# A change to a kernel

A Trainium2 kernel in raw Bass. Each change is traced through the code before it is run; then its result is given, and at the end why.

## The inputs

From the reference program:

~~~python
kernel_name = 'mk_sandwich_d1_jaxref_r4_19b08c'
~~~

The reference program's inputs, by name, type and shape:

~~~text
L0_attn_x: float32 [1, 2048, 512]
L0_attn_Wq: float32 [512, 512]
L0_attn_Wk: float32 [512, 512]
L0_attn_Wv: float32 [512, 512]
L0_attn_Wo: float32 [512, 512]
L0_attn_Wbeta: float32 [512, 16]
L0_attn_ln_w: float32 [16, 32]
L0_attn_ln_b: float32 [16, 32]
L0_attn_Wg1: float32 [512, 32]
L0_attn_Wg2: float32 [32, 512]
L0_attn_norm_w: float32 [512]
L0_ffn_gate_w: float32 [512, 1536]
L0_ffn_up_w: float32 [512, 1536]
L0_ffn_down_w: float32 [1536, 512]
L0_ffn_gate_scale: float32 [1536]
L0_ffn_up_scale: float32 [1536]
L0_ffn_down_scale: float32 [512]
~~~

## The kernel

This version passes the check below. Parts that the changes do not touch are left out, as marked.

~~~python
from contextlib import ExitStack
import numpy as np
import concourse.bass as bass
from concourse import mybir
F32 = mybir.dt.float32
F32R = mybir.dt.float32r
I32 = mybir.dt.int32
ALU = mybir.AluOpType
ACT = mybir.ActivationFunctionType
AX_X = mybir.AxisListType.X
P = 128
T, D = 2048, 512
H, DH = 16, 32
CH = 16
DG = 32
I = 1536
NT = T // P
NC = P // CH
KD = D // P
MI = I // P
RM = 2
NR = MI // RM
PAIR = 2 * P
KAPPA = float(DH) ** 0.5
# ... lines 25 to 31 stand in the diff
C_CHM = C_TRI + 64
C_ROW = C_CHM + 64
C_GPM = C_ROW + 8
C_HM = C_GPM + 2
C_NH = C_HM + 4
C_ONE = C_NH + 16
C_CEN = C_ONE + 16
NCONST = C_CEN + P
class Steps:
    def __init__(self, sem, names):
        self.sem, self.names, self.next = sem, names.split(), 0
    def one(self, name):
        assert self.names[self.next] == name, (name, self.names[self.next])
        self.next = (self.next + 1) % len(self.names)
        return self.sem, 1
    def at(self, name, n):
        return len(self.names) * n + self.names.index(name) + 1
class Each:
    def __init__(self, sem, stage, names):
        self.sems = {name: sem(f"{stage}_{name}") for name in names.split()}
# ... lines 52 to 55 left out
def begun(n):
    return not isinstance(n, int) or n >= 0
def build(nc, x, wq, wk, wv, wo, wbeta, wg1, wg2, norm_w, ln_w, ln_b, gate_w, up_w, down_w,
          gate_s, up_s, down_s, ln_wf, ln_bf, consts, out):
    ctx = ExitStack()
    with ctx:
        def sb(name, cols, dt=F32, rows=P):
            return ctx.enter_context(nc.sbuf_tensor(name, [rows, cols], dt))
        def sem(name):
            return ctx.enter_context(nc.semaphore(name))
        Wq, Wk, Wv, Wo = (sb(n, KD * D) for n in ("Wq", "Wk", "Wv", "Wo"))
        Wg1, Wb = sb("Wg1", KD * DG), sb("Wb", KD * H)
        Wg2 = sb("Wg2", D, rows=DG)
        GW, UW, DW = (sb(n, KD * I, F32R) for n in ("GW", "UW", "DW"))
        nw, nwK, gs, us = sb("nw", KD), sb("nwK", KD), sb("gs", MI), sb("us", MI)
        ds = sb("ds", D)
# ... lines 72 to 76 left out
        xt, xnT = sb("xt", D), sb("xnT", D)
        xn = dv = rT = sb("xn_dv_rT", D)
        qtok = kn = thT = sb("q_kn_th", D)
# ... lines 80 to 82 left out
        qT, qR, thR = ([sb(f"{n}{s}", D) for s in range(2)] for n in ("qT", "qR", "thR"))
        rR, kR = sb("rR", D), sb("kR", D)
        BDk = [sb(f"BDk{s}", 2 * NC * 2 * 64) for s in range(2)]
        BDq = sb("BDq", 2 * NC * 2 * 64)
        BDkR = sb("BDkR", NC * P)
# ... lines 88 to 99 left out
        qhR = [sb(f"qhR{s}", D) for s in range(2)]
        x1 = [sb(f"x1{n}", D) for n in range(4)]
        o1, o2 = sb("o1", D), sb("o2", D)
        ogT = o1
        xh, xl = sb("xh", KD * PAIR, F32R), sb("xl", KD * PAIR, F32R)
        fh, fl = sb("fh", D, F32R), sb("fl", D, F32R)
        f = sb("f", D)
        yb = [sb(f"yb{k}", D) for k in range(2)]
        xn2 = [sb(f"xn2{s}", D) for s in range(2)]
        norms = ("p", "a", "f", "y0", "y1")
        st_one, st_two = sb("st_one", 6), sb("st_two", 6)
        st = {n: st_two if n in ("f", "y1") else st_one for n in ("p", "a", "f", "y0", "y1")}
        mv = {n: sb(f"mv_{n}", 2) for n in norms}
        ve = {n: sb(f"ve_{n}", 1) for n in norms}
        rs = {n: sb(f"rs_{n}", 1) for n in norms}
        nm = {n: sb(f"nm_{n}", 1) for n in norms}
        nb = {n: sb(f"nb_{n}", 1) for n in norms}
# ... lines 117 to 124 stand in the diff
        kq, KH, pads = KAv[:, :, 0:CH], KAv[:, :, CH:48], KAv[:, :, 48:50]
        QH = bank[1]
        PA, G, U4, Y = bank[2:4], bank[4], bank[5], bank[6:8]
# ... lines 128 to 134 stand in the diff
        s_early = sem("s_early")
        s_x = sem("s_x")
        s_xr, s_out = ([sem(f"{n}{k}") for k in range(4)] for n in ("s_xr", "s_out"))
        norm_v = Steps(sem("norm_v"), "stats mv")
        norm_g = Steps(sem("norm_g"), "nm ve rs nb")
        norm_a = Steps(sem("norm_a"), "xn")
        prep_v = Each(sem, "prep_v", "kss qR kn d kR bx rR em er eM thR")
        prep_a = Each(sem, "prep_a", "xnT q ksq qT g1 beta BDk rT th")
        prep_t = Each(sem, "prep_t", "xnT q k qT v kT2 kT1 g1 beta dT gate cen brow")
        root_g = Steps(sem("root_g"), "kse rk")
        prep_g = Each(sem, "prep_g", "qb b1")
        diag_a = Steps(sem("diag_a"), "q0 q1")
        kdiag_a = Steps(sem("kdiag_a"), "k0 k1 k2 k3")
        chunk_a = Steps(sem("chunk_a"), "q")
        scan_t = Steps(sem("scan_t"), "kh upd qs qa")
        scan_v = Steps(sem("scan_v"), "bn p m at u g0 g1 s0 s1 t0 t1 vx S")
# ... lines 151 to 156 left out
        tail_v = Steps(sem("tail_v"), "as aa x1 fs fa")
# ... lines 158 to 172 left out
        def rows(t):
            return t[:, :].rearrange("p (m e) -> p m e", e=DH)
        def heads(t):
            return t[:, :].rearrange("p (h e) -> p h e", e=DH)
        def wide(t, n=DH):
# ... lines 178 to 183 left out
        def chunk_cols(t, j):
            return t[:, :].rearrange("p (gh j e) -> p gh j e", gh=2, e=DH)[:, :, j, :]
# ... lines 186 to 192 left out
            return t + 2 < NT, t + 1 < NT, t < NT, 0 <= t - 1 < NT, 0 <= t - 2 < NT
        def rounds(t, s, h):
            plan = [(h - 2, 5), (h - 1, 0), (h - 1, 1)] if s else [(h - 2, 2), (h - 2, 3), (h - 2, 4)]
            return {n: p for n, p in enumerate(plan) if is_pair(p[0])}
        def left_over(t, s, h):
            p, r = (h - 2, 4) if s else (h - 2, 1)
            return [(p, r)] if is_pair(p) else []
        def half_done(t, s, h):
            p, r = (h - 2, 3) if s else (h - 2, 0)
            return [(p, r)] if is_pair(p) else []
        def low(p, r):
            if r % 3 == 2:
                return low_v.sem, low_v.at("fl", 2 * p + r // 3)
            return low_g.sem, low_g.at("fl", 4 * p + (r // 3 * 2 + r % 3))
        def is_pair(p):
# ... lines 208 to 234 stand in the diff
            sp.dma_start(xt[:, :], x_t[0]).then_inc(s_x, 16)
            sp.dma_start(cst[:, :], consts).then_inc(s_const, 16)
            matrix(Wk, wk, s_wk)
            matrix(Wg1, wg1, s_early)
            matrix(Wb, wbeta, s_early)
            matrix(Wv, wv, s_wv)
            for dst, src in ((Wg2, wg2), (nw, norm_w), (wR, ln_w), (bR, ln_b), (wF, ln_wf), (bF, ln_bf)):
                sp.dma_start(dst[:, :], src).then_inc(s_small, 16)
            matrix(Wq, wq, s_wq)
# ... lines 244 to 250 stand in the diff
            sp.dma_start(ds[:, :], down_s.partition_broadcast(P)).then_inc(s_late, 16)
            def body(t, s, h):
                norm, prep, scan, post, tail = live(t)
                if norm:
                    sp.wait_ge(norm_a.sem, norm_a.at("xn", t + 1))
                    sp.dma_start(xt[:, :], x_t[t + 2]).then_inc(s_x, 16)
                if tail:
# ... lines 258 to 271 stand in the diff
                    sp.wait_ge(fin_v.sem, fin_v.at(f"out{k}", p))
                    sp.dma_start(out_t[n], x1[n % 4][:, :]).then_inc(s_out[n % 4], 16)
            timeline(body, lambda: None)
            for n in range(4):
                sp.wait_ge(s_out[n], 16 * NT // 4)
        @block.tensor
        def _(pe):
            mm = nc.tensor.matmul
            def proj(dst, W, n, blocks=range(KD)):
                for k in blocks:
                    ins = mm(dst, xnT[:, k * P:(k + 1) * P], W[:, k * n:(k + 1) * n], start=(k == 0), stop=(k == KD - 1))
                return ins
            def turn(dst, src, one):
                for g in range(4):
                    ins = nc.tensor.transpose(dst[:, g * P:(g + 1) * P], src[:, g * P:(g + 1) * P], ident)
# ... lines 287 to 292 left out
            def prep_q(t):
                pe.wait_ge(*prep_a.at("xnT", t))
                proj(PA[0][:, :], Wq, D).then_inc(*prep_t.one("q"))
# ... lines 296 to 306 left out
            def prep_k(t):
                pe.wait_ge(*prep_a.at("q", t))
                if begun(t - 3):
                    pe.wait_ge(tail_v.sem, tail_v.at("x1", t - 3))
                proj(PA[0][:, :], Wk, D).then_inc(*prep_t.one("k"))
            def prep_qT(t):
                turn(PA[1], qtok, prep_t.one("qT"))
            def prep_vv(t):
                pe.wait_ge(*prep_v.at("qR", t))
                proj(PA[1][:, :], Wv, D).then_inc(*prep_t.one("v"))
# ... lines 317 to 334 left out
            def read_state(n, j, s):
                c = NC * n + j
# ... lines 337 to 341 left out
                for gh in range(2):
                    for gp in range(2):
                        ins = mm(KAv[gp * 64:(gp + 1) * 64, gh, 0:48], bdk(s)[:, gh * NC + j, gp, :],
                                 SQv[c % 2][:, 2 * gh + gp, :], start=True, stop=True, skip_group_check=True)
                ins.then_inc(*scan_t.one("kh"))
            def write_state(n, j, s):
                c = NC * n + j
# ... lines 349 to 362 left out
                for gh in range(2):
                    for gp in range(2):
                        ins = mm(QH[gp * 64:(gp + 1) * 64, gh * DH:(gh + 1) * DH], bdq[:, j // 4, 2 * gp + gh, j % 4, :],
                                 S[c % 2][:, 2 * gh + gp, :], start=(gh == 0), stop=False, skip_group_check=True)
                ins.then_inc(*scan_t.one("qs"))
                for gh in range(2):
                    for gp in range(2):
                        p = slice(gp * 64, (gp + 1) * 64)
                        v = slice((2 * gh + gp) * DH, (2 * gh + gp + 1) * DH)
                        ins = mm(QH[p, gh * DH:(gh + 1) * DH], atb[p, gh, :], VX[p, v],
                                 start=False, stop=True, skip_group_check=True)
                ins.then_inc(*scan_t.one("qa"))
            def post_wo(n):
# ... lines 376 to 378 left out
                if not isinstance(n, int) or n + 2 < NT:
                    pe.wait_ge(*prep_a.at("th", n + 2))
                else:
                    if begun(n - 1):
                        pe.wait_ge(tail_v.sem, tail_v.at("x1", n - 1))
                for g in range(4):
                    ins = mm(PA[1][:, :], ogT[:, g * P:(g + 1) * P], Wo[:, g * D:(g + 1) * D], start=(g == 0), stop=(g == 3))
                ins.then_inc(*tail_t.one("wo"))
            def pair_xT(p):
                pe.wait_ge(tail_a.sem, tail_a.at("xf", 2 * p + 1))
                if begun(NR * p - 1):
                    pe.wait_ge(ffn_a.sem, ffn_a.at("silu", NR * p - 1))
                turn(G, xn2[0], pair_t.one("xT0"))
                if begun(NR * p - 1):
                    pe.wait_ge(ffn_v.sem, ffn_v.at("f", NR * p - 1))
                turn(U4, xn2[1], pair_t.one("xT1"))
            def ffn_up(W, b, p, r, q):
                m = RM * r + q
                for part in (xh, xl):
                    for k in range(KD):
                        ins = mm(b[:, q * PAIR:(q + 1) * PAIR], W[:, k * I + m * P:k * I + (m + 1) * P],
                                 part[:, k * PAIR:(k + 1) * PAIR], start=(part is xh and k == 0),
# ... lines 401 to 409 stand in the diff
                for q in range(RM):
                    ins = ffn_up(GW, G, p, r, q)
                ins.then_inc(*ffn_t.one("g"))
            def ffn_u(p, r, q):
                if q == 0 and begun(NR * p + (r - 1)):
                    pe.wait_ge(ffn_v.sem, ffn_v.at("f", NR * p + (r - 1)))
                ins = ffn_up(UW, U4, p, r, q)
                if q == RM - 1:
                    ins.then_inc(*ffn_t.one("u"))
# ... lines 419 to 426 stand in the diff
                    m = RM * r + q
                    for part in (fh, fl):
                        ins = mm(Y[k][:, :], part[:, q * PAIR + k * P:q * PAIR + (k + 1) * P], DW[:, m * D:(m + 1) * D],
                                 start=(m == 0 and part is fh), stop=(m == MI - 1 and part is fl))
                if k == 1:
                    ins.then_inc(*down_t.one("dn"))
            def body(t, s, h):
                norm, prep, scan, post, tail = live(t)
                o = 1 - s
                ffn = rounds(t, s, h)
                for j in range(NC):
                    if scan:
                        read_state(t, j, s)
                    if j == 0:
                        for p, r in half_done(t, s, h):
# ... lines 442 to 499 left out
                    if scan:
                        write_state(t, j, s)
            def prologue():
# ... lines 503 to 507 left out
                proj(PA[1][:, :], Wk, D).then_inc(*prep_t.one("k"))
# ... lines 509 to 515 left out
                proj(Y[1][:, :], Wv, D).then_inc(*prep_t.one("v"))
                pe.wait_ge(s_wq, 16)
                proj(G[:, :], Wq, D, (0, 1))
# ... lines 519 to 523 left out
                proj(G[:, :], Wq, D, (2, 3)).then_inc(*prep_t.one("q"))
# ... lines 525 to 535 left out
                pe.wait_ge(s_mask, 2)
            timeline(body, prologue)
        @block.scalar
        def _(act):
            fn = nc.scalar.activation
            def copy(dst, src, one):
                fn(dst, src, ACT.Copy).then_inc(*one)
# ... lines 543 to 547 left out
            def prep_q(t):
# ... lines 549 to 551 left out
                fn(qtok[:, :], PA[0][:, :], ACT.Silu).then_inc(*prep_a.one("q"))
            def prep_g1(t):
# ... lines 554 to 559 left out
                fn(bt[:, :], PA[0][:, P:P + H], ACT.Tanh, scale=0.5).then_inc(*prep_a.one("beta"))
            def prep_ksq(t):
# ... lines 562 to 564 left out
                fn(dv[:, :], PA[0][:, :], ACT.Square).then_inc(*prep_a.one("ksq"))
            def prep_qT(t, s, b=PA[1]):
                act.wait_ge(*prep_t.at("qT", t))
                for a in range(2):
                    for gp in range(2):
                        ins = fn(qT[s][64 * a:64 * a + 64, 256 * gp:256 * gp + 256],
                                 b[64 * gp:64 * gp + 64, 256 * a:256 * a + 256], ACT.Copy)
                ins.then_inc(*prep_a.one("qT"))
            def prep_BDk(t, s, a):
                if a == 0:
                    act.wait_ge(*prep_t.at("kT1", t))
                    if begun(NC * (t - 1) - 1):
                        act.wait_ge(scan_t.sem, scan_t.at("kh", NC * (t - 1) - 1))
                for h in (2 * a, 2 * a + 1):
                    q = slice(32 * h, 32 * h + 32)
                    for gp in range(2):
                        p = 64 * gp + 32 * (h % 2)
                        ins = fn(bdk(s)[q, :, gp, own(h)],
# ... lines 583 to 585 left out
            def diag_k(t, two):
                act.wait_ge(*prep_v.at("kR", t))
                last = NC * t + 2 * two - 3
# ... lines 589 to 592 left out
                for h in range(4):
                    ins = fn(bdkr[:, :, place, h * DH:(h + 1) * DH],
                             kR[:, :].rearrange("p (gh j e) -> p gh j e", gh=2, e=DH)[:, :, js], ACT.Identity,
                             scale=cst[:, C_HM + h:C_HM + h + 1])
                ins.then_inc(*kdiag_a.one(f"k{two}"))
            def prep_rT(t):
                act.wait_ge(*prep_t.at("dT", t))
                for m in range(4):
                    ins = fn(rT[:, m * P:(m + 1) * P], PA[0][:, m * P:(m + 1) * P], ACT.Identity,
                             scale=wF[:, m:m + 1], bias=wbF[:, m:m + 1])
                ins.then_inc(*prep_a.one("rT"))
            def prep_th(t):
                act.wait_ge(*prep_t.at("gate", t))
                fn(thT[:, :], PA[1][:, :], ACT.Tanh, scale=0.5).then_inc(*prep_a.one("th"))
            def diag_q(n, half, s):
                act.wait_ge(*prep_a.at("qT", n))
                if begun(NC * (n - 1) + 4 * half + 3):
                    act.wait_ge(scan_t.sem, scan_t.at("qs", NC * (n - 1) + 4 * half + 3))
                for h in range(4):
                    q = slice(32 * h, 32 * h + 32)
                    ins = fn(bdq[q, half, :, :, own(h)],
                             qT[s][q, :].rearrange("p (g f j c) -> p f g j c", g=4, f=2, j=4)[:, half], ACT.Copy)
                ins.then_inc(*diag_a.one(f"q{half}"))
            def chunk_q(n, j, s):
                if j == 0:
                    act.wait_ge(*prep_a.at("qT", n))
                fn(SQ[j % 2][:, :].rearrange("p (gh gp e) -> p gh gp e", gh=2, gp=2)[:, :, :, 0:CH],
                   qT[s][:, :].rearrange("p (gp gh j c) -> p j gh gp c", gp=2, gh=2, c=CH)[:, j], ACT.Copy)\
                    .then_inc(*chunk_a.one("q"))
            def take_qh(n, j, s):
                act.wait_ge(scan_t.sem, scan_t.at("qa", NC * n + j))
                if j == 0:
                    if begun(n - 2):
                        act.wait_ge(post_v.sem, post_v.at("n", n - 2))
                fn(chunk_cols(qhR[s], j), QH[:, 0:64].rearrange("p (gh e) -> p gh e", gh=2), ACT.Copy)\
                    .then_inc(*scan_a.one("qh"))
            def post_qsq(n, s):
                act.wait_ge(scan_a.sem, scan_a.at("qh", NC * n + NC - 1))
                if begun(n - 1):
                    act.wait_ge(tail_t.sem, tail_t.at("wo", n - 1))
                fn(o1[:, :], qhR[s][:, :], ACT.Square).then_inc(*post_a.one("qsq"))
            def post_osq(n):
                act.wait_ge(post_v.sem, post_v.at("og", n))
                fn(o1[:, :], o2[:, :], ACT.Square).then_inc(*post_a.one("osq"))
            def tail_xc(n):
                act.wait_ge(s_xr[n % 4], 16 * (n // 4) + 16)
                act.wait_ge(tail_g.sem, tail_g.at("nba", n))
                fn(x1[n % 4][:, :], x1[n % 4][:, :], ACT.Identity, bias=nb["a"][:, 0:1]).then_inc(*tail_a.one("xc"))
            def tail_xf(n, s, p):
# ... lines 642 to 647 stand in the diff
                act.wait_ge(fin_g.sem, fin_g.at("nby", n))
                fn(x1[n % 4][:, :], x1[n % 4][:, :], ACT.Identity, bias=nb[f"y{k}"][:, 0:1]).then_inc(*fin_a.one("yc"))
            def x_norm(t):
                act.wait_ge(norm_g.sem, norm_g.at("nb", t))
                if begun(t - 1):
                    act.wait_ge(*prep_t.at("cen", t - 1))
                fn(xn[:, :], xt[:, :], ACT.Identity, scale=rs["p"][:, 0:1], bias=nb["p"][:, 0:1])\
                    .then_inc(*norm_a.one("xn"))
            def pair_xh(p):
                if begun(NR * p - 1):
                    act.wait_ge(ffn_t.sem, ffn_t.at("u", NR * p - 1))
                for k, b in enumerate((G, U4)):
                    act.wait_ge(pair_t.sem, pair_t.at(f"xT{k}", p))
# ... lines 661 to 673 stand in the diff
                if c == 0:
                    act.wait_ge(s_late, 16 * 3)
                if begun(c - 1):
                    act.wait_ge(*(low(p, r - 1) if r else low(p - 1, NR - 1)))
                for q in range(RM):
                    ins = fn(f[:, q * PAIR:(q + 1) * PAIR], G[:, q * PAIR:(q + 1) * PAIR], ACT.Silu,
                             scale=gs[:, RM * r + q:RM * r + q + 1])
                ins.then_inc(*ffn_a.one("silu"))
            def ffn_fh(p, r):
                c = NR * p + r
                act.wait_ge(ffn_v.sem, ffn_v.at("f", c))
                if begun(c - 1):
                    act.wait_ge(down_t.sem, down_t.at("dn", c - 1))
                copy(fh[:, :], f[:, :], ffn_a.one("fh"))
            def body(t, s, h):
                norm, prep, scan, post, tail = live(t)
                o = 1 - s
                fin = s and is_pair(h - 2)
                ffn = rounds(t, s, h)
                for j in range(NC):
                    if scan and (prep or j + 1 < NC):
                        act.wait_ge(scan_t.sem, scan_t.at("kh", NC * t + j))
                        if j + 1 < NC:
# ... lines 697 to 704 stand in the diff
                        for p, r in left_over(t, s, h):
                            ffn_fh(p, r)
                        if prep:
                            prep_xnT(t + 1)
                        if tail and s:
                            tail_xc(t - 2)
                    if j == 1:
                        if tail and not s:
                            tail_xc(t - 2)
                        if scan:
                            diag_q(t, 1, s)
                        if prep:
                            prep_q(t + 1)
                    if j == 2:
                        if 0 in ffn:
# ... lines 720 to 728 left out
                    if j == 4:
                        if scan:
# ... lines 731 to 753 left out
                    if scan:
                        take_qh(t, j, s)
                    if j == 0:
                        if 0 in ffn:
                            ffn_silu(*ffn[0])
                        if scan:
# ... lines 760 to 762 left out
                    if j == 2 and scan:
# ... lines 764 to 776 left out
            def prologue():
# ... lines 778 to 780 left out
                fn(o1[:, :], PA[1][:, :], ACT.Square).then_inc(*prep_a.one("ksq"))
                act.wait_ge(*prep_t.at("beta", 0))
                copy(g1T[:, :], Y[0][0:DG, 0:P], prep_a.one("g1"))
                fn(bt[:, :], Y[0][:, P:P + H], ACT.Tanh, scale=0.5).then_inc(*prep_a.one("beta"))
# ... lines 785 to 787 left out
                fn(qtok[:, :], G[:, :], ACT.Silu).then_inc(*prep_a.one("q"))
# ... lines 789 to 795 left out
                fn(thT[:, :], U4[:, :], ACT.Tanh, scale=0.5).then_inc(*prep_a.one("th"))
# ... lines 797 to 800 left out
        def _(pool):
            tt = nc.gpsimd.tensor_tensor
            def power(dst, src, n, one):
                tt(dst, src, cst[:, C_NH:C_NH + n], ALU.pow).then_inc(*one)
            def scale_bias(k, steps, n, nm_name, ve_name, rs_name, nb_name):
                tt(nm[k][:, :], mv[k][:, 0:1], epses[:, 4:5], ALU.mult).then_inc(*steps.one(nm_name))
                tt(ve[k][:, :], mv[k][:, 1:2], epses[:, 3:4], ALU.add).then_inc(*steps.one(ve_name))
# ... lines 808 to 810 left out
                tt(nb[k][:, :], nm[k][:, :], rs[k][:, :], ALU.mult).then_inc(*steps.one(nb_name))
            def root(dst, src, eps, steps, add_name, name, n):
                tt(src, src, epses[:, eps:eps + 1].broadcast_to([P, H]), ALU.add).then_inc(*steps.one(add_name))
                pool.wait_ge(steps.sem, steps.at(add_name, n))
                power(dst, src, H, steps.one(name))
# ... lines 816 to 821 left out
            def prep_b1(t):
                pool.wait_ge(*prep_a.at("beta", t))
                tt(bt[:, :], bt[:, :], cst[:, C_ONE:C_ONE + H], ALU.add).then_inc(*prep_g.one("b1"))
            def scan_rho(n, j, s):
                c = NC * n + j
# ... lines 827 to 829 left out
                tt(rho2[:, :], rho[:, :], rho[:, :], ALU.mult).then_inc(*scan_g.one("rho2"))
# ... lines 831 to 833 left out
                tt(re[:, :].rearrange("p (gh gp) -> p gh gp", gh=2), wide(rho[:, :], 2), m, ALU.mult).then_inc(*scan_g.one("re"))
# ... lines 835 to 846 left out
            def fin_ry(p, k):
                pool.wait_ge(fin_v.sem, fin_v.at(f"ya{k}", p))
                scale_bias(f"y{k}", fin_g, 2 * p + k, "nm", "ve", "ry", "nby")
            def after_rows(c):
                pool.wait_ge(scan_v.sem, scan_v.at("vx", c))
            def prep_qb(t, s):
                pool.wait_ge(*prep_v.at("qR", t))
                m = qR[s][:, :].rearrange("p (gh j e) -> p gh j e", gh=2, e=DH)
                tt(m, m, bR[:, :].rearrange("p (gh e) -> p gh e", gh=2).unsqueeze(2).broadcast_to([P, 2, NC, DH]),
                   ALU.add).then_inc(*prep_g.one("qb"))
            def post_nw(n):
                pool.wait_ge(post_v.sem, post_v.at("n", n))
                m = o2[:, :].rearrange("p (gh j e) -> p gh j e", gh=2, e=DH)
                tt(m, m, wK[:, :].rearrange("p (gh e) -> p gh e", gh=2).unsqueeze(2).broadcast_to([P, 2, NC, DH]),
                   ALU.mult).then_inc(*post_g.one("nw"))
# ... lines 862 to 870 stand in the diff
                fin = s and is_pair(h - 2)
                ffn = rounds(t, s, h)
# ... lines 873 to 882 stand in the diff
                        for p, r in left_over(t, s, h):
                            if scan:
                                after_rows(NC * t)
                            ffn_fl(p, r)
                    if j == 1:
                        if tail and s:
                            tail_rf(t - 2)
                        if tail and not s:
                            tail_ra(t - 2)
                        if post:
                            post_rq(t - 1)
                    if j == 2:
                        if tail and not s:
                            tail_rf(t - 2)
                        if post:
                            if scan:
                                after_rows(NC * t + 2)
# ... lines 900 to 904 left out
                    if j == 4 and prep:
                        after_rows(NC * t + 4)
                        prep_qb(t + 1, o)
                    if j == 5 and post:
                        post_ro(t - 1)
                    if j == 6:
                        if 1 in ffn:
                            if scan:
                                after_rows(NC * t + 6)
                            ffn_fl(*ffn[1])
                        if prep:
                            prep_b1(t + 1)
                        if norm and not s:
                            norm_rs(t + 2)
                    if j == 7 and fin:
# ... lines 920 to 928 stand in the diff
                    nc.gpsimd.memset(b[:, :], 0.0).then_inc(s_zero, 1)
                prep_rk(0)
                prep_b1(0)
                norm_rs(1)
                pool.wait_ge(s_wo, 16)
                pool.wait_ge(s_setup, 4)
                for g in range(KD):
                    e = slice(g * D, (g + 1) * D)
                    ins = tt(Wo[:, e], Wo[:, e], nwK[:, g:g + 1].broadcast_to([P, D]), ALU.mult)
                ins.then_inc(s_wos, 1)
                prep_qb(0, 0)
            timeline(body, prologue)
        @block.vector
        def _(dve):
            tt, ts, stt = nc.vector.tensor_tensor, nc.vector.tensor_scalar, nc.vector.scalar_tensor_tensor
            red = nc.vector.tensor_reduce
            def norm_stats(src, k, steps, names, n):
                a, b = names
                nc.vector.bn_stats(st[k][:, :], src).then_inc(*steps.one(a))
# ... lines 948 to 953 left out
            def prep_kss(t):
                dve.wait_ge(*prep_a.at("ksq", t))
                red(kss[:, :], heads(dv), AX_X, ALU.add).then_inc(*prep_v.one("kss"))
            def prep_bx(t):
# ... lines 958 to 960 left out
                for gh in range(2):
                    e = bt[:, :].rearrange("p (gp gh h) -> p gh gp h", gp=2, gh=2)[:, gh]
                    ins = tt(bx[:, gh * 64:(gh + 1) * 64].rearrange("p (j gp h) -> p j gp h", j=NC, gp=2),
                             e.unsqueeze(1).broadcast_to([P, NC, 2, 4]),
                             cst[:, C_CHM:C_CHM + 64].rearrange("p (j gp h) -> p j gp h", j=NC, gp=2), ALU.mult)
                ins.then_inc(*prep_v.one("bx"))
            def turn(dst, src, one):
                nc.vector.transpose(rows(dst), feat(src)).then_inc(*one)
# ... lines 969 to 973 left out
            def prep_kn(t):
                dve.wait_ge(root_g.sem, root_g.at("rk", t))
                dve.wait_ge(*prep_t.at("qT", t))
                tt(heads(kn), heads(PA[0]), wide(rk[:, :]), ALU.mult).then_inc(*prep_v.one("kn"))
            def prep_d(t):
                dve.wait_ge(*prep_v.at("kn", t))
                dve.wait_ge(*prep_t.at("v", t))
                tt(dv[:, :], kn[:, :], PA[1][:, :], ALU.subtract).then_inc(*prep_v.one("d"))
# ... lines 982 to 992 left out
            def prep_eta(t, s, b=PA[0]):
                dve.wait_ge(*prep_t.at("brow", t))
                tt(em.rearrange("p (m h) -> p m h", h=8), b[:, 0:P].rearrange("p (m h) -> p m h", h=8),
                   cst[:, C_ROW:C_ROW + 8].unsqueeze(1).broadcast_to([P, 16, 8]), ALU.mult).then_inc(*prep_v.one("em"))
                dve.wait_ge(*prep_v.at("em", t))
                red(etaR[:, :], em.rearrange("p (m h) -> p m h", h=8), AX_X, ALU.add)\
                    .then_inc(*prep_v.one("er"))
                dve.wait_ge(*prep_v.at("er", t))
                tt(etaM[:, s * 32:(s + 1) * 32].rearrange("p (m gp) -> p m gp", gp=2),
                   wide(etaR[:, :], 2),
                   cst[:, C_GPM:C_GPM + 2].unsqueeze(1).broadcast_to([P, 16, 2]), ALU.mult).then_inc(*prep_v.one("eM"))
            def g2(t, w=DH):
                return t.rearrange("p (gh e) -> p gh e", e=w)
            def scan_front(n, j, s):
                c = NC * n + j
                dve.wait_ge(scan_t.sem, scan_t.at("kh", c))
                nc.vector.bn_stats(sy[:, :], KAv[:, :, CH:50].rearrange("p gh e -> p e gh")).then_inc(*scan_v.one("bn"))
                tt(g2(Pw), g2(w2K[:, :]), KH, ALU.mult).then_inc(*scan_v.one("p"))
                dve.wait_ge(scan_v.sem, scan_v.at("p", c))
                red(mP[:, :], g2(Pw), AX_X, ALU.add).then_inc(*scan_v.one("m"))
                tt(atb.rearrange("p gh (h c) -> p gh h c", c=CH),
                   kq.unsqueeze(2).broadcast_to([P, 2, 4, CH]),
                   cst[:, C_TRI:C_TRI + 64].rearrange("p (h c) -> p h c", c=CH).unsqueeze(1)
                   .broadcast_to([P, 2, 4, CH]), ALU.mult).then_inc(*scan_v.one("at"))
                dve.wait_ge(scan_v.sem, scan_v.at("m", c))
                stt(out=g2(u), in0=wide(mP[:, :]), scalar=-1.0 / DH, in1=g2(Pw),
                    op0=ALU.mult, op1=ALU.add).then_inc(*scan_v.one("u"))
            def scan_back(n, j, s):
                c = NC * n + j
# ... lines 1022 to 1026 left out
                for gh in range(2):
                    stt(out=g2(g)[:, gh], in0=g2(u)[:, gh], scalar=rho[:, gh:gh + 1], in1=r_j[:, gh, :],
                        op0=ALU.mult, op1=ALU.add).then_inc(*scan_v.one(f"g{gh}"))
                dve.wait_ge(scan_g.sem, scan_g.at("rho2", c))
                for gh in range(2):
                    dve.wait_ge(scan_v.sem, scan_v.at(f"g{gh}", c))
                    stt(out=g2(t_)[:, gh], in0=g2(g)[:, gh], scalar=rho2[:, gh:gh + 1], in1=KH[:, gh, :],
                        op0=ALU.mult, op1=ALU.mult, accum_out=dot[:, gh:gh + 1]).then_inc(*scan_v.one(f"s{gh}"))
                for gh in range(2):
                    dve.wait_ge(scan_v.sem, scan_v.at(f"s{gh}", c))
                    stt(out=g2(t_)[:, gh], in0=KH[:, gh, :], scalar=dot[:, gh:gh + 1], in1=g2(g)[:, gh],
                        op0=ALU.mult, op1=ALU.subtract).then_inc(*scan_v.one(f"t{gh}"))
                dve.wait_ge(scan_v.sem, scan_v.at("t1", c))
                dve.wait_ge(scan_g.sem, scan_g.at("re", c))
                tt(VX[:, :].rearrange("p (gh gp e) -> p gh gp e", gh=2, gp=2),
                   g2(t_).unsqueeze(2).broadcast_to([P, 2, 2, DH]),
                   g2(re[:, :], 2).unsqueeze(3).broadcast_to([P, 2, 2, DH]), ALU.mult).then_inc(*scan_v.one("vx"))
            def scan_state(n, j):
                c = NC * n + j
                dve.wait_ge(scan_t.sem, scan_t.at("upd", c))
                tt(S[(j + 1) % 2], S[j % 2], dS.rearrange("p (g e) -> p g e", e=DH), ALU.add).then_inc(*scan_v.one("S"))
            def post_qss(n):
                dve.wait_ge(post_a.sem, post_a.at("qsq", n))
                red(qss[:, :], rows(o1), AX_X, ALU.add).then_inc(*post_v.one("qss"))
            def post_n(n, s):
                dve.wait_ge(post_g.sem, post_g.at("rq", n))
                tt(rows(o2), rows(qhR[s]), wide(rq[:, :]), ALU.mult).then_inc(*post_v.one("n"))
            def post_o(n, s):
                dve.wait_ge(post_g.sem, post_g.at("nw", n))
                dve.wait_ge(*prep_g.at("qb", n))
                tt(o2[:, :], o2[:, :], qR[s][:, :], ALU.add).then_inc(*post_v.one("o"))
            def post_og(n, s):
                dve.wait_ge(post_v.sem, post_v.at("o", n))
                stt(out=o2[:, :], in0=thR[s][:, :], scalar=1.0, in1=o2[:, :], op0=ALU.add, op1=ALU.mult)\
                    .then_inc(*post_v.one("og"))
            def post_oss(n):
                dve.wait_ge(post_a.sem, post_a.at("osq", n))
                red(oss[:, :], rows(o1), AX_X, ALU.add).then_inc(*post_v.one("oss"))
            def post_on(n):
                dve.wait_ge(post_g.sem, post_g.at("ro", n))
                tt(rows(o2), rows(o2), wide(ro[:, :]), ALU.mult).then_inc(*post_v.one("on"))
# ... lines 1068 to 1073 left out
            def tail_x1(n):
                dve.wait_ge(tail_a.sem, tail_a.at("xc", n))
                m = x1[n % 4]
                stt(out=m[:, :], in0=PA[1][:, :], scalar=rs["a"][:, 0:1], in1=m[:, :], op0=ALU.mult, op1=ALU.add)\
                    .then_inc(*tail_v.one("x1"))
                dve.wait_ge(tail_v.sem, tail_v.at("x1", n))
                norm_stats(m[:, :], "f", tail_v, ("fs", "fa"), n)
            def pair_xl(p):
                dve.wait_ge(pair_a.sem, pair_a.at("xh", p))
                for k, b in enumerate((G, U4)):
                    v = [a[:, :].rearrange("p (k n) -> p k n", k=KD)[:, :, k * P:(k + 1) * P] for a in (xl, xh)]
                    ins = tt(v[0], b[:, :].rearrange("p (k n) -> p k n", k=KD), v[1].bitcast(F32), ALU.subtract)
                ins.then_inc(*pair_v.one("xl"))
            def ffn_f(p, r):
                c = NR * p + r
                dve.wait_ge(ffn_a.sem, ffn_a.at("silu", c))
                dve.wait_ge(ffn_t.sem, ffn_t.at("u", c))
                if c == 0:
                    dve.wait_ge(s_late, 16 * 3)
                for q in range(RM):
                    e = slice(q * PAIR, (q + 1) * PAIR)
                    ins = stt(out=f[:, e], in0=U4[:, e], scalar=us[:, RM * r + q:RM * r + q + 1], in1=f[:, e],
                              op0=ALU.mult, op1=ALU.mult)
                ins.then_inc(*ffn_v.one("f"))
            def ffn_fl(p, r):
                dve.wait_ge(ffn_a.sem, ffn_a.at("fh", NR * p + r))
                tt(fl[:, :], f[:, :], fh[:, :].bitcast(F32), ALU.subtract).then_inc(*low_v.one("fl"))
            def fin_y(p, k):
# ... lines 1102 to 1109 stand in the diff
            def fin_stats(p, k):
                dve.wait_ge(fin_v.sem, fin_v.at(f"y{k}", p))
                norm_stats(yb[k][:, :], f"y{k}", fin_v, (f"ys{k}", f"ya{k}"), p)
            def fin_out(p, k):
                n = 2 * p + k
                dve.wait_ge(fin_a.sem, fin_a.at("yc", n))
# ... lines 1116 to 1134 stand in the diff
                fin = s and is_pair(h - 2)
                ffn = rounds(t, s, h)
                if j == 0:
                    if tail and s:
                        tail_x1(t - 2)
                    if tail and not s:
                        tail_stats(t - 2)
                    if not s and is_pair(h - 3):
                        fin_out(h - 3, 1)
                if j == 1:
                    if tail and not s:
                        tail_x1(t - 2)
                    if 0 in ffn:
                        ffn_f(*ffn[0])
                    if norm and s:
                        x_stats(t + 2)
# ... lines 1151 to 1184 left out
            def body(t, s, h):
                norm, prep, scan, post, tail = live(t)
# ... lines 1187 to 1189 left out
                for j in range(NC):
                    if scan:
# ... lines 1192 to 1195 left out
                    if j == 1 and scan and t > 0:
# ... lines 1197 to 1204 left out
                        prep_kR(t + 1, o)
                    if j == 6 and post:
                        post_on(t - 1)
                    if j == 7 and prep:
                        prep_rR(t + 1, o)
                    if t >= 3:
                        background(t, s, h, j)
                    if scan:
                        scan_state(t, j)
                    if t < 3:
                        background(t, s, h, j)
                    if j == 2 and prep:
                        prep_kss(t + 1)
                    if j == 6 and fin:
                        fin_stats(h - 2, 0)
# ... lines 1220 to 1231 stand in the diff
                nc.vector.memset(pads[:, :, 1:2], -PAD).then_inc(s_mask, 1)
                x_stats(0)
                dve.wait_ge(s_small, 16 * 6)
                tt(wbF[:, :], wF[:, :], bF[:, :], ALU.mult).then_inc(s_setup, 1)
                ts(wK[:, :], wR, KAPPA, None, ALU.mult).then_inc(s_setup, 1)
                stt(out=w2K[:, :], in0=wR, scalar=KAPPA, in1=wR, op0=ALU.mult, op1=ALU.mult)\
                    .then_inc(s_setup, 1)
                ts(nwK[:, :], nw[:, :], KAPPA, None, ALU.mult).then_inc(s_setup, 1)
                dve.wait_ge(*prep_a.at("ksq", 0))
                red(kss[:, :], heads(o1), AX_X, ALU.add).then_inc(*prep_v.one("kss"))
                prep_bx(0)
                x_stats(1)
                dve.wait_ge(root_g.sem, root_g.at("rk", 0))
                tt(heads(kn), heads(PA[1]), wide(rk[:, :]), ALU.mult).then_inc(*prep_v.one("kn"))
                dve.wait_ge(*prep_t.at("v", 0))
                dve.wait_ge(*prep_v.at("kn", 0))
                tt(dv[:, :], kn[:, :], Y[1][:, :], ALU.subtract).then_inc(*prep_v.one("d"))
# ... lines 1249 to 1251 left out
                for m in range(4):
                    ins = ts(rT[:, m * P:(m + 1) * P], U4[:, m * P:(m + 1) * P], wF[:, m:m + 1], wbF[:, m:m + 1],
                             ALU.mult, ALU.add)
# ... lines 1255 to 1268 left out
def _consts():
# ... lines 1270 to 1283 left out
    table[:, C_CEN:C_CEN + P] = np.eye(P) - (tok[:, None] // DH == tok[None, :] // DH) / DH
    return table
def _by_row(a):
    a = a.reshape(2, 2, 4, DH).transpose(0, 2, 1, 3)[:, :, None]
    return np.broadcast_to(a, (2, 4, CH, 2, DH)).reshape(P, 2 * DH)
def _by_feature(a):
    a = a.reshape((2, 2, 2, 2, DH) + a.shape[1:])
    return a.transpose((3, 1, 0, 2) + tuple(range(4, a.ndim))).reshape((4, P) + a.shape[5:])
def kernel(L0_attn_x, L0_attn_Wq, L0_attn_Wk, L0_attn_Wv, L0_attn_Wo, L0_attn_Wbeta, L0_attn_ln_w, L0_attn_ln_b,
# ... lines 1293 to 1298 left out
    def columns(a):
        return _by_feature(a.T).reshape(D, -1).T
    A = {k: np.asarray(v) for k, v in locals().items() if k.startswith("L0_")}
    ins = {
        "x": A["L0_attn_x"].reshape(T, D), "wq": columns(A["L0_attn_Wq"]),
        "wk": columns(A["L0_attn_Wk"]), "wv": columns(A["L0_attn_Wv"]),
        "wo": _by_feature(A["L0_attn_Wo"]).reshape(D, D), "wbeta": A["L0_attn_Wbeta"], "wg1": A["L0_attn_Wg1"], "wg2": columns(A["L0_attn_Wg2"]),
        "norm_w": _by_feature(A["L0_attn_norm_w"]).T, "ln_w": _by_row(A["L0_attn_ln_w"]),
        "ln_b": _by_row(A["L0_attn_ln_b"]), "gate_w": blocks(A["L0_ffn_gate_w"], I),
        "up_w": blocks(A["L0_ffn_up_w"], I), "down_w": blocks(A["L0_ffn_down_w"], D),
# ... lines 1309 to 1318 left out
    args["out"] = nc.dram_tensor("out_0", (T, D), F32, kind="ExternalOutput").ap()
    build(nc, **args)
    r = _run(nc, [arrays], core_ids=[0])
    return r.results[0]["out_0"].reshape(1, T, D)
~~~

## The check

Each version is built for the chip and then run in the instruction-level simulator with its race detector on. The run must end, and the outputs must be finite and agree with the reference within bounds. A version can fail by a data race, a semaphore race, a deadlock, NaN or inf, wrong values, a read of memory that it has not written, or a refusal by the build. The simulator fills memory that was never written with NaN and refuses most reads of bytes that still belong to an earlier tile. The race detector takes semaphore waits and drains, with what follows from them, as order. Queue order serves between TensorE's matmuls and transposes, except in the row-tile case below; on another engine it does not order a compute instruction's write after an earlier compute instruction's read, whatever the distance. It also counts as data races, when nothing orders them, two engines on one PSUM bank and 32-partition quadrant, reads included; two matmuls from different row tiles of one tiling mode into one bank and quadrant; and two Pool instructions in which different Q7 cores both read or both write the same 16 partitions, the cores being counted from each operand's start partition. A wait on an engine's compute instruction covers its earlier compute instructions. Most reads of SBUF or PSUM bytes last written under another tensor's name are refused, padding included.

## Change 1, to the kernel above

~~~diff
--- before.py
+++ after.py
@@ -25,7 +25,6 @@
 EPS_LN = 1e-5
 EPS = 1e-6
 PAD = (DH * EPS / 2) ** 0.5
-LEAST = 1.5 * 2.0 ** 14
 C_ID = 0
 C_REP = C_ID + P
 C_TRI = C_REP + P
@@ -117,8 +116,9 @@
         kss = qss = oss = sb("sums", H)
         rk = rq = ro = sb("roots", H)
         pause = sb("pause", 1)
-        epses = sb("epses", 7)
-        wst, wmg = yb, x1[3]
+        epses = sb("epses", 5)
+        wst = [x1[2], x1[3], xn2[1]]
+        wmg = [yb[0], f]
         bank = [ctx.enter_context(nc.psum_tensor(f"bank{n}", [P, 512], F32)) for n in range(8)]
         KA, dS = bank[0][:, 0:100], bank[0][:, 128:256]
         KAv = KA.rearrange("p (gh e) -> p gh e", gh=2)
@@ -128,7 +128,7 @@
         s_const, s_small = sem("s_const"), sem("s_small")
         s_wk, s_wv, s_wq, s_wo = sem("s_wk"), sem("s_wv"), sem("s_wq"), sem("s_wo")
         s_stage = [sem(f"s_stage{n}") for n in range(len(wst))]
-        s_exp, s_over, s_magic, s_shift, s_quant = (sem(n) for n in ("s_exp", "s_over", "s_magic", "s_shift", "s_quant"))
+        s_magic, s_shift, s_quant = sem("s_magic"), sem("s_shift"), sem("s_quant")
         s_mask = sem("s_mask")
         s_zero, s_eps = sem("s_zero"), sem("s_eps")
         s_setup, s_wos, s_half, s_late = (sem(n) for n in ("s_setup", "s_wos", "s_half", "s_late"))
@@ -208,27 +208,19 @@
             return not isinstance(p, int) or 0 <= p < NT // 2
         atb = ATB[:, :].rearrange("p (gh r) -> p gh r", gh=2)
         UNITS = 3 * MI
-        def unit(u):
-            third, n = divmod(u, 12)
-            w = n // 4
-            return w, (n % 4 * 3 + third if w < 2 else 4 * third + n % 4) * D
-        def quantized(third, n):
-            return s_quant, 12 * third + n
-        def unit_at(t, j):
-            c = NC * t + j
-            return [c] if 0 <= c < UNITS else []
-        def unit_before(t, j):
-            return unit_at(t, j - 1)
+        def units(t, j):
+            c = NC * t + j if isinstance(t, int) else -1
+            return [u for u in range(c * 3 // 2, (c + 1) * 3 // 2) if u < UNITS] if c >= 0 else []
+        def last_units(t, j):
+            return units(t, j - 1) if j else units(t - 1, NC - 1) if isinstance(t, int) and t else []
         def own(h):
             return slice(CH * (h % 2 * 2 + h // 2), CH * (h % 2 * 2 + h // 2 + 1))
-        def pool_free(t, j):
-            return j != 3 and (t == 0 or j not in (1, 5))
         block = ctx.enter_context(nc.Block())
         @block.sync
         def _(sp):
             def stage(u):
-                w, e = unit(u)
-                sp.dma_start(wst[u % 2][:, :], (gate_w, up_w, down_w)[w][:, e:e + D]).then_inc(s_stage[u % 2], 16)
+                src = (gate_w, up_w, down_w)[u % 3]
+                sp.dma_start(wst[u % 3][:, :], src[:, u // 3 * D:(u // 3 + 1) * D]).then_inc(s_stage[u % 3], 16)
             def matrix(dst, src, s):
                 sp.dma_start(dst[:, :].rearrange("p (k n) -> p k n", k=KD),
                              src.rearrange("(k p) n -> p k n", p=P)).then_inc(s, 16)
@@ -244,7 +236,7 @@
             sp.wait_ge(norm_a.sem, norm_a.at("xn", 0))
             sp.dma_start(xt[:, :], x_t[1]).then_inc(s_x, 16)
             matrix(Wo, wo, s_wo)
-            for u in range(2):
+            for u in range(3):
                 stage(u)
             for dst, src in ((gs, gate_s), (us, up_s)):
                 sp.dma_start(dst[:, :], src).then_inc(s_late, 16)
@@ -258,14 +250,14 @@
                     n = t - 2
                     if n >= 4:
                         sp.wait_ge(s_out[n % 4], 16 * (n // 4))
-                    elif n == 3:
+                    elif n >= 2:
                         sp.wait_ge(s_quant, UNITS)
                     sp.dma_start(x1[n % 4][:, :], x_t[n]).then_inc(s_xr[n % 4], 16)
                 for j in range(NC):
-                    for u in unit_before(t, j):
-                        if u + 2 < UNITS:
+                    for u in last_units(t, j):
+                        if u + 3 < UNITS:
                             sp.wait_ge(s_quant, u + 1)
-                            stage(u + 2)
+                            stage(u + 3)
                 if is_pair(h - 3 + s):
                     p, k = h - 3 + s, 1 - s
                     n = 2 * p + k
@@ -401,9 +393,9 @@
                                  stop=(part is xl and k == KD - 1))
                 return ins
             def ffn_g(p, r):
-                if p == 0:
-                    pe.wait_ge(*quantized(r // 2, 8))
                 if r == 0:
+                    if p == 0:
+                        pe.wait_ge(s_quant, UNITS)
                     pe.wait_ge(pair_v.sem, pair_v.at("xl", p))
                 if begun(NR * p + (r - 1)):
                     pe.wait_ge(ffn_a.sem, ffn_a.at("silu", NR * p + (r - 1)))
@@ -419,8 +411,6 @@
             def ffn_down(p, r, k):
                 if k == 0:
                     pe.wait_ge(*low(p, r))
-                    if p == 0:
-                        pe.wait_ge(*quantized(r // 2, 12))
                     if r == 0 and p > 0:
                         pe.wait_ge(fin_v.sem, fin_v.at("y1", p - 1))
                 for q in range(RM):
@@ -642,6 +632,8 @@
                 act.wait_ge(tail_g.sem, tail_g.at("nbf", n))
                 if begun(p - 1):
                     act.wait_ge(pair_t.sem, pair_t.at(f"xT{s}", p - 1))
+                elif s:
+                    act.wait_ge(s_quant, UNITS)
                 fn(xn2[s][:, :], x1[n % 4][:, :], ACT.Identity, scale=rs["f"][:, 0:1], bias=nb["f"][:, 0:1])\
                     .then_inc(*tail_a.one("xf"))
             def fin_yc(n, k):
@@ -661,13 +653,6 @@
                     ins = fn(xh[:, :].rearrange("p (k n) -> p k n", k=KD)[:, :, k * P:(k + 1) * P],
                              b[:, :].rearrange("p (k n) -> p k n", k=KD), ACT.Copy)
                 ins.then_inc(*pair_a.one("xh"))
-            def magic(u):
-                act.wait_ge(s_exp, u + 1)
-                if u == 0:
-                    act.wait_ge(s_eps, 7)
-                fn(wmg[:, :], wmg[:, :], ACT.Relu, scale=2.0 ** 20, bias=epses[:, 5:6]).then_inc(s_over, 1)
-                act.wait_ge(s_over, u + 1)
-                fn(wmg[:, :], wmg[:, :], ACT.Identity, bias=epses[:, 6:7]).then_inc(s_magic, 1)
             def ffn_silu(p, r):
                 c = NR * p + r
                 act.wait_ge(ffn_t.sem, ffn_t.at("g", c))
@@ -697,8 +682,6 @@
                             chunk_q(t, j + 1, s)
                         else:
                             chunk_q(t + 1, 0, o)
-                    for u in unit_before(t, j):
-                        magic(u)
                     if j == 0:
                         if post:
                             post_qsq(t - 1, o)
@@ -862,9 +845,6 @@
             def ffn_fl(p, r):
                 pool.wait_ge(ffn_a.sem, ffn_a.at("fh", NR * p + r))
                 tt(fl[:, :], f[:, :], fh[:, :].bitcast(F32), ALU.subtract).then_inc(*low_g.one("fl"))
-            def shift(u):
-                pool.wait_ge(s_magic, u + 1)
-                tt(wst[u % 2][:, :], wmg[:, :], wst[u % 2][:, :], ALU.subtract).then_inc(s_shift, 1)
             def body(t, s, h):
                 norm, prep, scan, post, tail = live(t)
                 o = 1 - s
@@ -873,10 +853,6 @@
                 for j in range(NC):
                     if scan:
                         scan_rho(t, j, s)
-                    if scan and pool_free(t, j):
-                        for u in unit_before(t, j):
-                            after_rows(NC * t + j)
-                            shift(u)
                     if j == 0:
                         if tail and s:
                             tail_ra(t - 2)
@@ -920,9 +896,9 @@
                         fin_ry(h - 2, 0)
                         fin_ry(h - 2, 1)
             def prologue():
-                for n, eps in enumerate((EPS, DH * EPS, 4 * DH * EPS, EPS_LN, -1.0, -LEAST, LEAST)):
+                for n, eps in enumerate((EPS, DH * EPS, 4 * DH * EPS, EPS_LN, -1.0)):
                     nc.gpsimd.memset(epses[:, n:n + 1], eps).then_inc(s_eps, 1)
-                pool.wait_ge(s_eps, 7)
+                pool.wait_ge(s_eps, 5)
                 pool.wait_ge(s_const, 16)
                 norm_rs(0)
                 for b in (BDk[0], BDq, BDk[1]):
@@ -1102,8 +1078,6 @@
                 dve.wait_ge(down_t.sem, down_t.at("dn", NR * p + NR - 1))
                 if p > 0:
                     dve.wait_ge(fin_v.sem, fin_v.at(f"out{k}", p - 1))
-                else:
-                    dve.wait_ge(s_quant, UNITS)
                 if p == 0 and k == 0:
                     dve.wait_ge(s_late, 16 * 3)
                 tt(yb[k][:, :], Y[k][:, :], ds[:, :], ALU.mult).then_inc(*fin_v.one(f"y{k}"))
@@ -1116,19 +1090,22 @@
                 m = x1[n % 4]
                 stt(out=m[:, :], in0=yb[k][:, :], scalar=rs[f"y{k}"][:, 0:1], in1=m[:, :], op0=ALU.mult, op1=ALU.add)\
                     .then_inc(*fin_v.one(f"out{k}"))
-            def exponent(u):
-                dve.wait_ge(s_stage[u % 2], 16 * (u // 2 + 1))
-                if u:
-                    dve.wait_ge(s_quant, u)
-                ts(wmg[:, :].bitcast(I32), wst[u % 2][:, :].bitcast(I32), 0x7F800000, 0x00400000,
-                   ALU.bitwise_and, ALU.bitwise_or).then_inc(s_exp, 1)
+            def magic(u):
+                dve.wait_ge(s_stage[u % 3], 16 * (u // 3 + 1))
+                if u >= 2:
+                    dve.wait_ge(s_quant, u - 1)
+                m = wmg[u % 2]
+                ts(m[:, :].bitcast(I32), wst[u % 3][:, :].bitcast(I32), 0x7F800000, 0x00400000,
+                   ALU.bitwise_and, ALU.bitwise_or).then_inc(s_mask, 1)
+                dve.wait_ge(s_mask, u + 3)
+                ts(m[:, :], m[:, :], 1.5 * 2.0 ** -6, 2.0 ** 20, ALU.max, ALU.mult).then_inc(s_magic, 1)
             def shift(u):
                 dve.wait_ge(s_magic, u + 1)
-                tt(wst[u % 2][:, :], wmg[:, :], wst[u % 2][:, :], ALU.subtract).then_inc(s_shift, 1)
+                tt(wst[u % 3][:, :], wst[u % 3][:, :], wmg[u % 2][:, :], ALU.add).then_inc(s_shift, 1)
             def quantize(u):
-                w, e = unit(u)
                 dve.wait_ge(s_shift, u + 1)
-                tt((GW, UW, DW)[w][:, e:e + D], wmg[:, :], wst[u % 2][:, :], ALU.subtract).then_inc(s_quant, 1)
+                tt((GW, UW, DW)[u % 3][:, u // 3 * D:(u // 3 + 1) * D], wst[u % 3][:, :], wmg[u % 2][:, :], ALU.subtract)\
+                    .then_inc(s_quant, 1)
             def background(t, s, h, j):
                 norm, prep, scan, post, tail = live(t)
                 o = 1 - s
@@ -1220,12 +1197,11 @@
                         fin_stats(h - 2, 1)
                     if j == 7 and prep:
                         prep_eta(t + 1, o)
-                    for u in unit_before(t, j):
-                        if not pool_free(t, j):
-                            shift(u)
+                    for u in last_units(t, j):
+                        shift(u)
                         quantize(u)
-                    for u in unit_at(t, j):
-                        exponent(u)
+                    for u in units(t, j):
+                        magic(u)
             def prologue():
                 nc.vector.memset(S[0], 0.0).then_inc(s_mask, 1)
                 nc.vector.memset(pads[:, :, 0:1], PAD)
~~~

### Trace

1. Hunks in order.
   - LEAST goes.
   - epses shrinks from 7 to 5 columns. wst becomes x1[2], x1[3], xn2[1]; wmg becomes yb[0], f.
   - s_exp and s_over go; s_stage grows to three.
   - unit, quantized, unit_at, unit_before and pool_free give way to units/last_units, 1.5 units per step.
   - SP stages three deep, and x1 loads wait for n >= 2.
   - PE waits s_quant 36 once in ffn_g; the ffn_down wait goes.
   - ACT tail_xf gains a wait; ACT magic goes.
   - Pool shift goes; Pool memsets five eps columns.
   - DVE fin_y loses its s_quant wait.
   - DVE takes magic, shift and quantize, with s_mask counted in magic.

2. Schedule by hand, `range(c * 3 // 2, (c + 1) * 3 // 2)`. c=0 gives {0}; c=1 gives {1,2}; c=2 gives {3}; c=3 gives {4,5}; c=8 gives {12}; c=9 gives {13,14}; c=23 gives {34,35}; c=24 starts at 36 and is filtered out. All 36 units appear once. `last_units(t, 0)` takes units(t-1, 7), so units 34 and 35 are shifted and quantized at t=3, j=0. Coverage: u//3 runs 0..11, times 512 is 6144 columns, the width of GW, UW (4*1536) and DW (12*512).

3. Can a step holding two units clobber a wmg buffer? Units 1,2 and 4,5 have different parity. magic(2) rewrites wmg[0], last read by quantize(0); its wait is `s_quant, u - 1` = 1. At c=1 DVE issues shift(0), quantize(0), then magic(1), magic(2), so the value is reachable. magic(3) at c=2 waits for 2 after quantize(1). magic(35) waits for 34, and units up to 33 were quantized before it. Both the order and the reachability hold.

4. DVE read-after-write. The mask op writes m and increments s_mask; the max/mult op waits `s_mask, u + 3`. Two earlier increments are printed: the memsets of S[0] and of pads[:, :, 1:2], both on nc.vector. So u=0 waits for 3, the first mask op; u=35 waits for 38. shift waits s_magic u+1 and quantize waits s_shift u+1; both count in issue order. The Trainium skill's Vector engine page warns that consecutive DVE operations without a semaphore can read stale data; here every step has its wait.

5. Does reuse of s_mask upset `pe.wait_ge(s_mask, 2)`? Every printed increment comes from DVE in one sequence, and the two memsets precede any magic. Value 2 or more can only follow both memsets, and a wait on an engine's compute instruction covers its earlier compute instructions. An increment in an omitted line would disturb the count, but PE's 2 matches the two printed ones.

6. Staging. stage(0..2) is issued before the bodies; stage(u+3) waits `s_quant, u + 1`, after quantize(u) has read the buffer. The slot is u%3 and the threshold 16*(u//3+1): unit 3 wants 32 on slot 0. Only one DMA is in flight per semaphore, since unit u's load was awaited by magic(u). Trip at a boundary: magic(13) at c=9 needs stage(13), issued at SP body t=1, j=0, from unit 10. DVE quantizes 10 at the end of c=8, ahead of c=9. Last: u=32 stages 35. The SP x1 waits for n >= 2 come at t=4, after all staging, so SP does not block itself.

7. Release of the borrowed buffers.
   - x1[2] and x1[3]: the DMA loads for n=2 and n=3 wait s_quant 36 (`elif n >= 2`).
   - xn2[1]: first written by tail_xf with s=1, p=0, where begun(-1) is false, so `elif s` waits for 36.
   - f: first written by ffn_silu(0,0), which waits ffn_t "g", and PE reached that matmul after `pe.wait_ge(s_quant, UNITS)`.
   - yb[0]: fin_y(0,0) dropped its wait but keeps down_t "dn", issued by PE after the same s_quant wait. The order follows transitively, and s_quant 36 means quantize(35), thus all wmg reads, completed.

   The lost wait is therefore replaced.

8. Weights read by PE: GW, UW and DW. ffn_g(0,0) waits for 36 before any FFN matmul. ffn_u and the down matmuls follow on the PE queue, and down also waits low(p, r). Dropping `quantized(r // 2, 12)` is covered.

9. Deadlock suspicion at t=3. ACT tail_xf(1) waits for 36, reached only when DVE ends c=24, which needs scan_state(24) and PE's "upd" of 24. Could PE already be blocked on pair_xT(0), awaiting xf 1? The exact PE position of pair_xT lies in omitted lines. However, xf needs tail_g nbf, from Pool's tail_rf, at Pool j=1 when s is 1, after scan_rho(3,1). If scan_rho's omitted waits follow scan_front(25), which needs PE's kh of 25, issued after write_state(24), then in the passing code xf 1 already depended on PE being past write_state(24). The printed names fit that. The same chain puts xl, hence ffn_g(0,0), later still. DVE's own path through c=24 needs tail_x1(1) from tail_xc, an ACT item at j=0 ahead of xf. No cycle appears.

10. Removed waits. Pool's removed after_rows calls served only the removed shift, and occurred only for c up to 36, so the later bodies never had them. ACT's `s_eps, 7` leaves with magic. Pool's own wait becomes 5, matching five memsets. Columns 3 and 4 of epses remain, and printed uses reach no column above 4. An s_eps wait above 5 in an omitted line cannot be seen.

11. Values. Old: relu(2^20*m - 1.5*2^14) + 1.5*2^14, that is max(2^20*m, 1.5*2^14). New: max(m, 1.5*2^-6)*2^20, the same number. m is 1.5*2^e, so magic has spacing 2^(e-3), giving three mantissa bits. Old rounding was M-(M-w); new is (w+M)-M. Magic is exact, and the sum stays in M's binade because |w| < 2^(e+1) is tiny beside it. Ties round to even either way: M/ulp is even, so parity is symmetric. The results match.

12. Legality. The and/or pair on I32 views is as before. max and mult take fp32 immediates on SBUF. tt add writes wst in place with equal shapes. quantize writes F32R as before. Every operand starts at partition 0, so the DVE quadrant hang does not arise. Space shrinks by the epses columns; the net semaphore count falls by one. No PSUM bank is touched.

13. Weighing. No fault is found in the printed lines. The riskiest access is fin_y's write of yb[0] without its s_quant wait, closed by ffn_g's `pe.wait_ge(s_quant, UNITS)` through "dn"; next is xn2[1], closed by `elif s`. Residual doubt is the placement of omitted PE and ACT calls at t=3. The forecast is a pass.

Verdict before the run: it passes the check (chance of passing: 86 in 100).

### Result

The version passed the check. It also gave the right result on a Trainium2 chip.

## Why change 1 passed

A near version deadlocked:

~~~text
DeadlockException: Deadlock detected!
simulate(): machine quiescent with 59 timeline(s) still parked — deadlock:
  core 0 I-10109: parked on SemWait { wait: SyncWait { sync_type: semaphore, id: 111, ant_name: Some("s_quant"), wait_mode: sem_ge_imm, wait_value: Some(1), wait_reg: None }, receive_overhead_ns: 7 }
  core 0 I-366: parked on SemWait { wait: SyncWait { sync_type: semaphore, id: 172, ant_name: Some("scan_v"), wait_mode: sem_ge_imm, wait_value: Some(38), wait_reg: None }, receive_overhead_ns: 29 }
[cut]
~~~

From that version to this one:

~~~diff
--- before.py
+++ after.py
@@ -1198,4 +1198,7 @@
                     if j == 7 and prep:
                         prep_eta(t + 1, o)
+                    for u in last_units(t, j):
+                        shift(u)
+                        quantize(u)
                     for u in units(t, j):
                         magic(u)
~~~

The likeliest place to break was the new two-buffer, three-slot pipeline that now lives almost wholly on DVE. Every wait on `s_quant` depends on `quantize` being issued, since the printed code increments it nowhere else. What keeps it alive is the loop `for u in last_units(t, j):` with `shift(u)` and `quantize(u)`, placed before `for u in units(t, j):`. At c=1 unit 0 is quantized first, so `magic(2)`, which waits for `u - 1` = 1, can proceed.

The near version lacks exactly those three lines. `magic(0)` and `magic(1)` have no `s_quant` wait, but `magic(2)` then waits for 1 for ever; SP's `stage(3)` also waits for `s_quant, u + 1` = 1. The message shows an instruction parked on `s_quant` with `wait_value: Some(1)`; which of the two is not named. The other parked wait, `scan_v` at 38, is likely downstream: 13 names per step puts 38 in c=2, at "vx" (26+12), which DVE never issues once it is stuck at the end of c=1.

The rule comes from the code: a wait needs a reachable increment. With the lines present, units 34 and 35 are quantized at t=3, j=0, so `pe.wait_ge(s_quant, UNITS)` and the buffer releases are met.

The trace in hindsight. The forecast was right. Step 3 decided it: it found `magic(2)` waiting for 1 after `quantize(0)`, the point where the near version stops; steps 6 and 7 closed slot reuse and the borrowed buffers.

Step 12's "the net semaphore count falls by one" holds on a recount. The old code has five names, `s_exp, s_over, s_magic, s_shift, s_quant`, and two `s_stage`: seven. The new code has three and three: six. That is a fall of one. 

Steps 5, 9 and 10 rested on left-out lines: other `s_mask` increments, PE and ACT order at t=3, and other `s_eps` waits. Step 9 also guessed at `scan_rho`'s waits. The pass settles these for the simulator, and the chip gave the right result.

To carry over. When a staged pipeline is moved to one engine with its steps split across loop trips, check that the call which raises the release semaphore is issued before the first wait on it in that queue, and that the last units are drained before the consumers' full-count wait.
